# A change to a kernel

A Trainium2 kernel in raw Bass. Each change is traced through the code before it is run; then its result is given, and at the end why.

## The inputs

From the reference program:

~~~python
kernel_name = 'mk_adaln_ffn_d2_seqx_r4_6e709a'
~~~

The reference program's inputs, by name, type and shape:

~~~text
x: float32 [4, 512, 512]
fside_BxSxS_0: float32 [4, 512, 512]
cond_512: float32 [4, 128]
L0_cond_w: float32 [512]
L0_cond_u: float32 [512]
L0_ffn_router_w: float32 [512, 8]
L0_ffn_gate_w: float32 [8, 512, 512]
L0_ffn_up_w: float32 [8, 512, 512]
L0_ffn_down_w: float32 [8, 512, 512]
L0_ffn_shared_gate_w: float32 [512, 512]
L0_ffn_shared_up_w: float32 [512, 512]
L0_ffn_shared_down_w: float32 [512, 512]
L1_cond_w: float32 [512]
L1_cond_u: float32 [512]
L1_ffn_w1: float32 [2048, 512]
L1_ffn_w2: float32 [512, 2048]
~~~

## The kernel

This version passes the check below. Parts that the changes do not touch are left out, as marked.

~~~python
from contextlib import ExitStack
import concourse.bass as bass
from concourse import mybir
F32 = mybir.dt.float32
BF16 = mybir.dt.bfloat16
I32 = mybir.dt.int32
U32 = mybir.dt.uint32
ALU = mybir.AluOpType
ACT = mybir.ActivationFunctionType
AX = mybir.AxisListType
P = 128
FAR = 3.0e38
MAGIC = 12582912.0
EPS = 1e-5
TINY = 2.0 ** -60
class Steps:
    def __init__(self, eng, sem):
        self.eng, self.sem, self.base, self.n = eng, sem, 0, 0
    def mark(self, ins):
        self.n += 1
        ins.then_inc(self.sem, 1)
    def settle(self):
        self.eng.wait_ge(self.sem, self.base + self.n)
    def enter(self, i, per, first=0):
        self.start, self.per = self.base + self.n, per
        self.base, self.n = i * per + (self.start - first * per), 0
    def leave(self, count):
        assert self.n == self.per, (self.n, self.per)
        self.base, self.n = self.start + count * self.per, 0
def build(nc, x, xt, ft, cond, pvec, router, shared_w, expert_w, w1t, w2t, out, slot_rows, slot_out):
    B, KC, _, T = xt.shape
    C = KC * P
    TD = cond.shape[1]
    E = expert_w.shape[0]
    F = expert_w.shape[4]
    FF = w1t.shape[2]
    KF = F // P
    KG = FF // P
    TQ = T // P
    NT = B * TQ
    NCH = B * KC
    NS = NT + E - 1
    NU = 2 * NT
    WE = 3 * KC * F
    W = T + 1
    FIRST = 4
    STEPS_A = NT + FIRST + 1
    REST = 2
# ... lines 49 to 55 left out
    def chunk_at(z):
        if z < NCH:
            return z
        n = z - REST
        return n if NCH <= n < 2 * NCH else None
    def ytok_tiles(k):
        b, c = k // 4, k % 4
        if b == B - 1:
            return [4 * b + q for q in ((0,), (1, 2, 3), (), ())[c]]
        return [k]
    def units_of(s):
        if s < 8:
            return [2 * s, 2 * s + 1]
        return [u for u in range(3 * s - 26, 3 * s - 23) if u < NU] if s >= 14 else []
    def ratios_of(s):
        return [s] if s < 2 else [2 * s - 2, 2 * s - 1] if s < 4 else [s + 2] if s + 2 < NCH else []
    def wbuf(u):
        return (u % 2, u // 2) if u < NT else (u % 4, (u - NT) // 4 + (NT // 2 if u % 4 < 2 else 0))
    def w_rows(u):
        return w2t[:, u, :] if u < NT else w1t[:, (u - NT) // 4, (u - NT) % 4 * 512:((u - NT) % 4 + 1) * 512]
    with ExitStack() as ctx:
        def sb(name, shape, dt=F32):
            return ctx.enter_context(nc.sbuf_tensor(name, shape, dt))
        def sem(name):
            return ctx.enter_context(nc.semaphore(name))
# ... lines 81 to 85 left out
        yslot = region[:, 0:2 * KC * T].rearrange("p (a t) -> p a t", t=T)
        shT = region[:, 2 * KC * T:4 * KC * T].rearrange("p (a k t) -> p a k t", a=2, k=KF)
        w1flat = region[:, 0:2 * KC * T].bitcast(BF16)
        w2flat = region[:, 2 * KC * T:4 * KC * T].bitcast(BF16)
        w1T = w1flat.rearrange("p (k f) -> p k f", k=KC)
        w2T = w2flat.rearrange("p (g c) -> p g c", g=KG)
        wexp = sb("wexp", [P, 2 * WE])
        wsh = wexp[:, WE:2 * WE].rearrange("p (m k f) -> p m k f", m=3, k=KC)
        kT = sb("kT", [P, 2, T])
        ex = sb("ex", [P, 2, 2, T])
# ... lines 96 to 100 left out
        wraw = [tx[:, 0, :], tx[:, 1, :], ex[:, 0, 0, :], ex[:, 0, 1, :]]
        work = sb("work", [P, 11, 512])
        gtanh = work[:, 0, :]
        gt1 = work[:, 1, :]
        hE = [work[:, 2, :], work[:, 3, :]]
        zero = work[:, 3, :]
        xe = work[:, 4:6, :]
        wstat_in = work[:, 4:6, :]
        xeT = work[:, 6:8, :].rearrange("p a (k t) -> p a k t", k=KC)
        rt = work[:, 6:8, :].rearrange("p a (k t) -> p (a k) t", t=NT * E)
        heT = work[:, 8, :].rearrange("p (k t) -> p k t", k=KC)
        rs = work[:, 8, 0:240].rearrange("p (k s) -> p k s", k=10)
        oE = work[:, 9:11, :]
        cmp3 = work[0:1, 9, 0:384].rearrange("p (a s e) -> p a s e", a=2, e=8)
        tabf = work[0:1, 9, 384:480].rearrange("p (a s) -> p a s", a=3)
        lgT = work[:, 9, :]
        upper = work[:, 10, 0:P]
        cnd = work[:, 0, :].rearrange("p (b t) -> p b t", b=B)
        ident = sb("ident", [P, P])
        identb = sb("identb", [P, P], BF16)
        ones = sb("ones", [P, P])
        iota_e = sb("iota_e", [P, E])
        iota_j = sb("iota_j", [P, NT])
        iota_s = sb("iota_s", [P, 24])
        sign_e = sb("sign_e", [P, E])
        par = sb("par", [P, 4, KC])
        tf = sb("tf", [P, B])
        dhalf = sb("dhalf", [P, B])
# ... lines 129 to 152 left out
        bank = [ctx.enter_context(nc.psum_tensor(f"bank{i}", [P, 512], F32)) for i in range(8)]
        GPS = bank[0:2]
        UPS = bank[2:4]
        DPS, YPS, CPS, MPS = bank[4:8]
        XPS = MPS
        HTP = UPS[1]
        decp = CPS[:, 0:2 * KC * B].rearrange("p (a b) -> p a b", b=B)
        s_const = sem("s_const")
        s_par = sem("s_par")
# ... lines 162 to 199 left out
        s_u = sem("s_u")
# ... lines 201 to 204 left out
        s_dn = sem("s_dn")
# ... lines 206 to 218 left out
        s_ehtr = sem("s_ehtr")
        s_ehT = sem("s_ehT")
        s_eo = sem("s_eo")
        s_oe = sem("s_oe")
        s_ost = [sem("s_ost0"), sem("s_ost1")]
        s_filled = sem("s_filled")
        s_rtr = sem("s_rtr")
        s_rev = sem("s_rev")
        s_wr = [sem(f"s_wr{j}") for j in range(4)]
        s_wrnd = sem("s_wrnd")
# ... lines 229 to 233 left out
        s_rnd1 = sem("s_rnd1")
        s_q1 = sem("s_q1")
        s_q1tr = sem("s_q1tr")
        s_q1T = [sem("s_q1T0"), sem("s_q1T1")]
        s_q1Ta = sem("s_q1Ta")
        s_hh = sem("s_hh")
        s_gelu = sem("s_gelu")
        s_y1 = sem("s_y1")
        s_amax = sem("s_amax")
        s_rnd = sem("s_rnd")
        s_q2 = sem("s_q2")
        s_q2T = [sem("s_q2T0"), sem("s_q2T1")]
        s_out = sem("s_out")
        s_fin = sem("s_fin")
        s_store = [sem("s_store0"), sem("s_store1")]
        s_vstep = sem("s_vstep")
        s_gstep = sem("s_gstep")
        s_astep = sem("s_astep")
        N_CONST = 17
        def late(a, n):
            return wexp[:, a * 512:(a + n) * 512]
        gel = late(0, 8).rearrange("p (a f) -> p a f", a=2)
        t1 = late(8, 2).rearrange("p (a c) -> p a c", a=2)
        y1 = late(10, 1)
        q1 = late(11, 1).bitcast(BF16).rearrange("p (a c) -> p a c", a=2)
        q1T = late(12, 1).bitcast(BF16).rearrange("p (a k t) -> p a k t", a=2, k=KC)
        q2 = late(13, 4).bitcast(BF16).rearrange("p (a f) -> p a f", a=2)
        q2T = late(17, 4).bitcast(BF16).rearrange("p (a g t) -> p a g t", a=2, g=KG)
        fin = late(21, 2).rearrange("p (a c) -> p a c", a=2)
        HPS = bank[0:4]
        OPS = bank[4:6]
        QPS = bank[6][:, :].bitcast(BF16)
        def down_bank(m):
            return YPS if m % 2 else DPS
        def gated_in(z):
            k = z - FIRST
            if not 0 <= k < NT or k % 4 == 3:
                return []
            return [k, k + 1] if k % 4 == 2 else [k]
        def route_1(dve, st, v_):
            def one(ins):
                st.mark(ins)
                st.settle()
            t_e = [P, NT, E]
            f = lambda k: rt[:, k, :].rearrange("p (t e) -> p t e", e=E)
# ... lines 279 to 289 left out
            def one(ins):
                st.mark(ins)
                st.settle()
# ... lines 293 to 333 left out
            dve.sem_inc(s_tab, 1)
        block = ctx.enter_context(nc.Block())
        @block.sync
        def _(sp):
            def k_load(n):
                if n >= 2:
                    sp.wait_ge(s_num, n - 1)
                sp.dma_start(kT[:, n % 2], f_v[n % NCH]).then_inc(s_k[n % 2], 16)
            def x_load(n):
                if n >= 2:
                    sp.wait_ge(s_gm, n - 1)
                sp.dma_start(tx[:, n % 2], xt_v[n]).then_inc(s_x[n % 2], 16)
            k_load(0)
            sp.dma_start(par[:, :, :], pvec).then_inc(s_par, 16)
            k_load(1)
            x_load(0)
            x_load(1)
            sp.dma_start(rw[:, :, :], router).then_inc(s_rw, 16)
            for n in range(NCH + 4):
                if n >= 2:
                    k_load(n)
                if 2 <= n < NCH:
                    x_load(n)
                if n < NCH:
                    for j, w in enumerate((w_rows(NT + n), w_rows(n))):
                        if n >= 1:
# ... lines 360 to 368 left out
                if NCH - 4 <= n < NCH:
                    for s in range(NT + 2 * (n - NCH + 4), min(NT + 2 * (n - NCH + 4) + 2, NS)):
                        sp.dma_start(moe_v[s], zero).then_inc(s_zero, 16)
            def matrix(e, m):
                if e:
                    sp.wait_ge(s_wl[m], 16 * e)
                dst = wexp[:, (e % 2) * WE:(e % 2 + 1) * WE].rearrange("p (m k f) -> p m k f", m=3, k=KC)
                sp.dma_start(dst[:, m], expert_w[e, m]).then_inc(s_wl[m], 16)
            def rounds_of(e, row, first):
                return sp.value_load(tabi[0:1, row, e:e + 1], min_val=first + 1, max_val=first + NS)
            for e in range(E):
# ... lines 380 to 386 left out
                if e == 1:
                    sp.wait_ge(s_u, NT)
                if e >= 2:
                    sp.wait_ge(s_u, rounds_of(e - 2, 3, NT))
                matrix(e, 1)
                if e == 1:
# ... lines 393 to 399 left out
            for a in range(2):
                sp.wait_ge(s_ost[a], stored[a])
                sp.sem_inc(s_filled, 1)
            def turn_1(t):
                sp.wait_ge(s_q1, t + 1)
                sp.wait_ge(s_hh, 4 * (t - 1))
                sp.dma_start(q1T[:, t % 2], q1[:, t % 2], transpose=True).then_inc(s_q1T[t % 2], 16)
            def turn_2(t):
                sp.wait_ge(s_q2, 2 * t + 2)
                if t >= 2:
                    sp.wait_ge(s_out, t - 1)
                sp.dma_start(q2T[:, t % 2], q2[:, t % 2], transpose=True).then_inc(s_q2T[t % 2], 16)
            def store(t):
                sp.wait_ge(s_fin, t + 1)
                sp.dma_start(out_v[t], fin[:, t % 2]).then_inc(s_store[t % 2], 16)
            for t in range(NT):
                if t + 2 < NT:
                    turn_1(t + 2)
                if t >= 1:
                    turn_2(t - 1)
                if t >= 4:
                    store(t - 4)
            turn_2(NT - 1)
            for t in range(NT - 4, NT):
                store(t)
            for a in range(2):
                sp.wait_ge(s_store[a], 16 * NT // 2)
                sp.wait_ge(s_ost[a], 16 * ((NS + 1 - a) // 2))
        @block.gpsimd
        def _(pool):
            st = Steps(pool, s_gstep)
            g = nc.gpsimd
            g.iota(rowid[:], pattern=[[P, NT]], base=0, channel_multiplier=1).then_inc(s_const, 1)
            g.memset(ident[:], 0.0).then_inc(s_const, 1)
            g.memset(ones[:], 1.0).then_inc(s_const, 1)
# ... lines 435 to 440 left out
            g.iota(iota_e[:], pattern=[[1, E]], base=-E, channel_multiplier=0,
                   allow_small_or_imprecise_dtypes=True).then_inc(s_const, 1)
            g.iota(iota_j[:], pattern=[[P, NT]], base=0, channel_multiplier=0,
                   allow_small_or_imprecise_dtypes=True).then_inc(s_const, 1)
            g.iota(iota_s[:], pattern=[[1, 24]], base=0, channel_multiplier=0,
                   allow_small_or_imprecise_dtypes=True).then_inc(s_const, 1)
            g.iota(sign_e[:], pattern=[[0, E // 2], [-2, 2]], base=1, channel_multiplier=0,
                   allow_small_or_imprecise_dtypes=True).then_inc(s_const, 1)
            g.memset(magic[:], MAGIC).then_inc(s_const, 1)
            g.memset(nmagic[:], -MAGIC).then_inc(s_const, 1)
            g.memset(half[:], 0.5).then_inc(s_const, 1)
            pool.wait_ge(s_const, 5)
            g.tensor_copy(identb[:], ident[:]).then_inc(s_const, 1)
            g.tensor_tensor(out=sel[:], in0=ident[:, 0:E], in1=ident[:, 32:32 + E], op=ALU.add).then_inc(s_const, 1)
            for j in (2, 3):
                pool.wait_ge(s_const, N_CONST + j - 4)
                g.tensor_tensor(out=sel[:], in0=sel[:], in1=ident[:, 32 * j:32 * j + E], op=ALU.add).then_inc(s_const, 1)
            def guards(n):
                p, l, c = n % 2, n // NCH, n % KC
                if n < NCH + 4:
                    pool.wait_ge(s_k[p], 16 * (n // 2 + 1))
                else:
                    pool.wait_ge(s_kp[p], 16 * ((n - NCH - 4) // 2 + 1))
                if n >= 2:
                    pool.wait_ge(s_den, n - 1)
                    pool.wait_ge(s_euv, n - 1)
                    pool.wait_ge(s_src, n - 1)
                g.tensor_scalar(ex[:, p, 0], kT[:, p], 30.0, -FAR, ALU.min, ALU.max).then_inc(s_grd, 1)
                g.tensor_scalar(ex[:, p, 1], kT[:, p], u30[:, l, c:c + 1], -FAR, ALU.min, ALU.max).then_inc(s_grd, 1)
            def sources(n):
                p = n % 2
                pool.wait_ge(s_src, n + 1)
                if n >= 1:
                    pool.wait_ge(s_fwd, 2 * n)
                g.tensor_tensor(out=src[:, 1], in0=src[:, 0], in1=kT[:, p], op=ALU.mult).then_inc(s_pre, 1)
            def bonus(n):
                p = n % 2
                pool.wait_ge(s_exp, n + 1)
                pool.wait_ge(s_pre, n + 1)
                g.tensor_tensor(out=kT[:, p], in0=ex[:, p, 1], in1=kT[:, p], op=ALU.mult).then_inc(s_euv, 1)
            def numerator(n):
                pool.wait_ge(s_hn, n + 1)
                pool.wait_ge(s_euv, n + 1)
                g.tensor_tensor(out=h_num, in0=h_num, in1=kT[:, n % 2], op=ALU.add).then_inc(s_num, 1)
            def gated(n):
                pool.wait_ge(s_num, n + 1)
                pool.wait_ge(s_tx, n + 1)
                g.tensor_tensor(out=h_num, in0=h_num, in1=tx[:, n % 2], op=ALU.mult).then_inc(s_gm, 1)
            def k_load(n):
                pool.wait_ge(s_num, n - 1)
                g.dma_start(kT[:, n % 2], f_v[n % NCH]).then_inc(s_kp[n % 2], 16)
            def add_x(m):
                pool.wait_ge(s_dn, m + 1)
                g.indirect_dma_start(resid[:, m * C:(m + 1) * C], None, x_rows,
                                     bass.IndirectOffsetOnAxis(ap=rowid[:, m:m + 1], axis=0),
                                     compute_op=ALU.add).then_inc(s_resid, 16)
# ... lines 497 to 509 left out
            def scatter(t):
                pool.wait_ge(s_ytok, t + 1)
                g.indirect_dma_start(slot_rows[:, :], bass.IndirectOffsetOnAxis(ap=pos[:, t:t + 1], axis=0),
                                     ytok[:, t * C:(t + 1) * C], None).then_inc(s_scat, 16)
            pool.wait_ge(s_par, 16)
            pool.wait_ge(s_u30, 1)
            guards(0)
            sources(0)
            bonus(0)
            for z in range(STEPS_A):
# ... lines 520 to 532 left out
                if z == NCH + 1:
                    pool.wait_ge(s_zero, 16 * (NS + 1 + E - 1))
                    pool.wait_ge(s_pos, 1)
                    for t in range(NT):
# ... lines 537 to 574 left out
        def _(act):
            a_ = nc.scalar.activation
            def exps(n):
                p, l, c = n % 2, n // NCH, n % KC
                act.wait_ge(s_grd, 2 * n + 1)
                a_(ex[:, p, 0], ex[:, p, 0], ACT.Exp).then_inc(s_ek, 1)
                act.wait_ge(s_grd, 2 * n + 2)
                a_(ex[:, p, 1], ex[:, p, 1], ACT.Exp, bias=par[:, 2 + l, c:c + 1]).then_inc(s_exp, 1)
            def source(n):
                l, b, c = n // NCH, n // KC % B, n % KC
                act.wait_ge(s_ek, n + 1)
                if n >= 1:
                    act.wait_ge(s_fwd, 2 * n - 1)
                a_(src[:, 0], ex[:, n % 2, 0], ACT.Copy, scale=cee[:, l * KC + c, b:b + 1]).then_inc(s_src, 1)
            def gates(n):
                p, b = n % 2, n // KC
                act.wait_ge(s_x[p], 16 * (n // 2 + 1))
                a_(tx[:, p], tx[:, p], ACT.Tanh, scale=0.5).then_inc(s_th, 1)
                act.wait_ge(s_th, n + 1)
                a_(tx[:, p], tx[:, p], ACT.Identity, scale=osh[:, b:b + 1], bias=osh[:, b:b + 1]).then_inc(s_tx, 1)
            def squares(n):
                for j in range(2):
                    act.wait_ge(s_ws[j], 16 * (n + 1))
                    a_(wstat_in[:, j], wstat_in[:, j], ACT.Square, accum_out=wstat[:, j, n:n + 1]).then_inc(s_stat, 1)
            def gate_tanh(k):
                act.wait_ge(s_g, k + 1)
                if k:
                    act.wait_ge(s_gt, k)
                a_(gtanh, GPS[k % 2][:, :], ACT.Tanh, scale=0.5).then_inc(s_tanh, 1)
            def scores(b):
                t = slice(4 * b, 4 * b + 4)
                act.wait_ge(s_top, b + 1)
                a_(score[:, t], top[:, t], ACT.Tanh, scale=0.5).then_inc(s_sct, 1)
                act.wait_ge(s_sct, b + 1)
                a_(score[:, t], score[:, t], ACT.Identity, scale=0.5, bias=half[:, 0:1]).then_inc(s_score, 1)
            def logit_copy(b):
                act.wait_ge(s_lgmm, b + 1)
                if b:
                    act.wait_ge(s_lgtr, b)
                a_(lgT, MPS[:, :], ACT.Copy).then_inc(s_lgT, 1)
            def down_copy(m):
                act.wait_ge(s_down, m + 1)
                a_(resid[:, m * C:(m + 1) * C], down_bank(m)[:, :], ACT.Copy).then_inc(s_dn, 1)
            def ytok_copy(t):
                act.wait_ge(s_ytr, t + 1)
                act.wait_ge(s_score, t // 4 + 1)
                a_(ytok[:, t * C:(t + 1) * C], YPS[:, :], ACT.Copy, scale=score[:, t:t + 1]
                   ).then_inc(s_ytok, 1)
            def xe_load(s):
                if s >= 2:
                    act.wait_ge(s_xetr, s - 1)
                act.dma_start(xe[:, s % 2], rows_v[s]).then_inc(s_xe[s % 2], 16)
            def xe_copy(s):
                act.wait_ge(s_xetr, s + 1)
                if s >= 2:
                    act.wait_ge(s_u, NT + s - 1)
                a_(xeT[:, s % 2].rearrange("p k t -> p (k t)"), XPS[:, :], ACT.Copy).then_inc(s_xeT, 1)
            def he_copy(s):
                act.wait_ge(s_ehtr, s + 1)
                if s:
                    act.wait_ge(s_eo, s + 1)
                a_(heT.rearrange("p k t -> p (k t)"), HTP[:, :], ACT.Copy).then_inc(s_ehT, 1)
            def o_copy(s):
                p = s % 2
                act.wait_ge(s_eo, s + 2)
                if s >= 2:
                    act.wait_ge(s_ost[p], 16 * (s // 2))
                a_(oE[:, p], DPS[:, :], ACT.Copy).then_inc(s_oe, 1)
                act.wait_ge(s_oe, s + 1)
                act.dma_start(moe_v[s], oE[:, p]).then_inc(s_ost[p], 16)
            def r_out(j):
                b, c = j // KC, j % KC
                act.wait_ge(s_rtr, j + 1)
                if j == 0:
                    act.wait_ge(s_scat, 16 * NT)
                a_(r1tok[:, b * TQ * C:(b + 1) * TQ * C].rearrange("p (q c) -> p q c", q=TQ)[:, :, c * P:(c + 1) * P],
                   YPS[:, :].rearrange("p (q c) -> p q c", q=TQ), ACT.Copy, scale=osh[:, b:b + 1]).then_inc(s_rev, 1)
            def ternary(u):
                a, before = wbuf(u)
                act.wait_ge(s_wr[a], 16 * (before + 1))
                act.wait_ge(s_rms, 1)
                if u == NT:
                    act.wait_ge(s_rtr, NCH)
                a_(wraw[a], wraw[a], ACT.Identity, scale=wq[:, int(u < NT), 4:5], bias=magic[:, 0:1]
                   ).then_inc(s_wrnd, 1)
                act.wait_ge(s_wrnd, u + 1)
                i = u - NT
                dst = w2T[:, u, :] if u < NT else w1T[:, i // 4, i % 4 * 512:(i % 4 + 1) * 512]
                a_(dst, wraw[a], ACT.Sign, bias=nmagic[:, 0:1]).then_inc(s_tern, 1)
            act.dma_start(cnd, cond.unsqueeze(0).to_broadcast([P, B, TD])).then_inc(s_cnd, 16)
            act.wait_ge(s_par, 16)
            a_(ew[:], par[:, 0:2, :].rearrange("p a k -> p (a k)"), ACT.Exp).then_inc(s_tf, 1)
            act.wait_ge(s_tf, 2)
            a_(tf[:], dhalf[:], ACT.Tanh, scale=0.5).then_inc(s_tf, 1)
            a_(ew[:], ew[:], ACT.Exp, scale=-1.0).then_inc(s_tf, 1)
            act.wait_ge(s_dec, 1)
            exps(0)
            source(0)
            gates(0)
            act.wait_ge(s_const, N_CONST)
            for z in range(STEPS_A):
                n, k = chunk_at(z), z - FIRST
                nxt = n + 1 if n is not None and n != NCH - 1 else NCH if z == NCH else None
                c = k % 4
                done = k // 4 * 4
                if z == NCH + 3:
                    act.wait_ge(s_scat, 16 * NT)
                    act.wait_ge(s_stat, NU)
                    xe_load(0)
# ... lines 684 to 689 left out
                    xe_load(3)
                if 4 <= k < NT and c == 0:
                    down_copy(k - 2)
                if c in (1, 2) and 0 <= k < NT:
                    gate_tanh(k)
                if k == NT - 2:
# ... lines 696 to 703 left out
                if z < NCH:
                    squares(z)
                if 3 <= k < NT - 1 and c == 3:
                    down_copy(done + 1)
                if 0 <= k < NT and c == 0:
                    logit_copy(k // 4)
                    gate_tanh(k)
                if z + 1 < NCH:
                    gates(z + 1)
                if 0 <= k < NT and c == 0:
                    scores(k // 4)
                for t in ytok_tiles(k) if 0 <= k < NT and c < 3 else ():
                    ytok_copy(t)
                if 0 <= k < NT - 4 and c == 2:
                    gate_tanh(k + 1)
                    for t in ytok_tiles(k + 1):
                        ytok_copy(t)
                if z == NCH + FIRST:
                    down_copy(NT - 2)
                    down_copy(NT - 1)
                if z == NCH + 2:
                    act.wait_ge(s_sq, 1)
                    a_(wq[:, :, 1:2], wq[:, :, 0:1], ACT.Sqrt).then_inc(s_sq, 1)
            gate_tanh(NT)
            for s in range(NS):
                n = chunk_at(STEPS_A + s)
                if s:
                    o_copy(s - 1)
                if n is not None and n + 1 < 2 * NCH:
                    exps(n + 1)
                if s + 1 < NS:
                    gate_tanh(NT + s + 1)
                for j in ratios_of(s)[0:1]:
                    r_out(j)
                he_copy(s)
                if s + 2 < NS:
                    xe_copy(s + 2)
                for j in ratios_of(s)[1:]:
                    r_out(j)
                if s + 4 < NS:
                    xe_load(s + 4)
                if n is not None and n + 1 < 2 * NCH:
                    source(n + 1)
                for u in units_of(s):
                    ternary(u)
            a_(sc[:, 0, 15:16], half[:], ACT.Gelu)
            o_copy(NS - 1)
            def tanh_1(t):
                act.wait_ge(s_x1, t + 1)
                if t >= 2:
                    act.wait_ge(s_y1, t - 1)
                a_(t1[:, t % 2], resid[:, t * C:(t + 1) * C], ACT.Tanh, scale=0.5).then_inc(s_t1, 1)
            def gelu(t, j):
                act.wait_ge(s_hh, 4 * t + j + 1)
                if t >= 2 and j == 0:
                    act.wait_ge(s_q2, 2 * t - 2)
                a_(gel[:, t % 2, j * 512:(j + 1) * 512], HPS[j][:, :], ACT.Gelu,
                   scale=rsc1[:, t:t + 1]).then_inc(s_gelu, 1)
            def scale_2(t, h):
                a = t % 2
                act.wait_ge(s_amax, t + 1)
                a_(gel[:, a, h * 1024:(h + 1) * 1024], gel[:, a, h * 1024:(h + 1) * 1024], ACT.Identity,
                   scale=sc[:, a, 6:7], bias=magic[:, 0:1]).then_inc(s_rnd, 1)
            def scaled_1(t):
                act.wait_ge(s_sc1, t + 1)
                if t:
                    act.wait_ge(s_q1, t)
                a_(y1, r1tok[:, t * C:(t + 1) * C], ACT.Identity, scale=sc[:, t % 2, 1:2], bias=magic[:, 0:1]
                   ).then_inc(s_rnd1, 1)
            def q1T_copy(t):
                act.wait_ge(s_q1tr, t + 1)
                a_(q1T[:, t].rearrange("p k t -> p (k t)"), QPS[:, 0:512], ACT.Copy).then_inc(s_q1Ta, 1)
            tanh_1(0)
            tanh_1(1)
            scaled_1(0)
            tanh_1(2)
            q1T_copy(0)
            scaled_1(1)
            tanh_1(3)
            for t in range(NT + 1):
                if t < NT:
                    gelu(t, 0)
                    if t == 0:
                        q1T_copy(1)
                    gelu(t, 1)
                if t >= 1:
                    scale_2(t - 1, 0)
                if t + 2 < NT:
                    scaled_1(t + 2)
                if t < NT:
                    gelu(t, 2)
                if t >= 1:
                    scale_2(t - 1, 1)
                if t < NT:
                    gelu(t, 3)
                if t + 4 < NT:
                    tanh_1(t + 4)
        @block.tensor
        def _(pe):
            pe.sem_inc(s_eo, 1)
            pe.wait_ge(s_const, N_CONST)
            mm, tr = nc.tensor.matmul, nc.tensor.transpose
            def four(out, src_, idt, done):
                for q in range(4):
                    last = tr(out[:, q * P:(q + 1) * P], src_(q), idt)
                last.then_inc(done, 1)
            def r_tr(j):
                pe.wait_ge(s_yq, NCH + j + 1)
                if j == 0:
                    pe.wait_ge(s_dn, NT)
                    pe.wait_ge(s_ytok, NT)
                else:
                    pe.wait_ge(s_rev, j)
                four(YPS, lambda q: yslot[:, j % 8, q * P:(q + 1) * P], ident[:], s_rtr)
            def e_in(s):
                pe.wait_ge(s_xe[s % 2], 16 * (s // 2 + 1))
                if s >= 1:
                    pe.wait_ge(s_xeT, s)
                else:
                    pe.wait_ge(s_pos, 1)
                four(XPS, lambda q: xe[:, s % 2, q * P:(q + 1) * P], ident[:], s_xetr)
            def down(m):
                pe.wait_ge(s_h, 4 * (m // 4 + 1))
                if m >= 2:
                    pe.wait_ge(s_dn, m - 1)
                if m % 2:
                    pe.wait_ge(s_ytok, 4 * (m // 4 + 1))
                for j in range(KF):
                    last = mm(down_bank(m)[:, :], shT[:, m // 4 % 2, j, m % 4 * P:(m % 4 + 1) * P], wsh[:, 2, j, :],
                              start=j == 0, stop=j == KF - 1)
                last.then_inc(s_down, 1)
            def logits(b):
                if b == 0:
                    pe.wait_ge(s_rw, 16)
                else:
                    pe.wait_ge(s_lg, b)
                for j in range(KC):
                    last = mm(MPS[32 * j:32 * j + 32, :], rw[:, j, :], y0T[:, b % 2, j, :], start=True, stop=True)
                last.then_inc(s_lgmm, 1)
            def logit_rows(b):
                pe.wait_ge(s_lgT, b + 1)
                for q in range(TQ):
                    last = mm(MPS[:, q * E:(q + 1) * E], lgT[:, q * P:(q + 1) * P], sel[:], start=True, stop=True)
                last.then_inc(s_lgtr, 1)
            def y_tr(tiles):
                for t in tiles:
                    if t >= 1:
                        pe.wait_ge(s_ytok, t)
                    if t >= 4:
                        pe.wait_ge(s_dn, t // 4 * 4)
                    four(YPS, lambda j: y0T[:, t // 4 % 2, j, t % 4 * P:(t % 4 + 1) * P], ident[:], s_ytr)
            for k in range(NT):
# ... lines 856 to 865 left out
                for j in range(KC):
                    last = mm(GPS[k % 2][:, :], wsh[:, 0, j, c * P:(c + 1) * P], yb[:, j, :],
                              start=j == 0, stop=j == KC - 1)
                    if j == KC - 1:
                        last.then_inc(s_g, 1)
                if c == 0:
                    logit_rows(b)
# ... lines 873 to 876 left out
                for j in range(KC):
                    last = mm(UPS[k % 2][:, :], wsh[:, 1, j, c * P:(c + 1) * P], yb[:, j, :],
                              start=j == 0, stop=j == KC - 1)
                    if j == KC - 1:
                        last.then_inc(s_u, 1)
                y_tr(tiles[1:2])
                y_tr(tiles[2:])
# ... lines 884 to 886 left out
                if k == NCH - FIRST:
# ... lines 888 to 890 left out
                    mm(MPS[:, 128:256], upper, rt[:, 5, :], start=True, stop=True)
                    mm(MPS[:, 256:384], ones[:], rt[:, 5, :], start=True, stop=True).then_inc(s_cum, 1)
            down(NT - 4)
            pe.wait_ge(s_sq, 1)
# ... lines 895 to 898 left out
            down(NT - 1)
            def e_product(m_, ps, done, at, s):
                for k in range(KC):
                    last = mm(ps[:, :], xeT[:, s % 2, k, :], wexp[:, bass.ds(at + (m_ * KC + k) * F, F)],
                              start=k == 0, stop=k == KC - 1)
                last.then_inc(done, 1)
            def e_weights(s):
                return pe.value_load(tabi[0:1, 1, s:s + 1], min_val=0, max_val=WE)
            def e_loaded(s, m):
                pe.wait_ge(s_wl[m], pe.value_load(tabi[0:1, 0, s:s + 1], min_val=16, max_val=16 * E))
            def e_gate(s):
                at = e_weights(s)
                e_loaded(s, 0)
                pe.wait_ge(s_xeT, s + 1)
                pe.wait_ge(s_gt, NT + s - 1)
                e_product(0, GPS[s % 2], s_g, at, s)
            def e_up(s):
                at = e_weights(s)
                e_loaded(s, 1)
                pe.wait_ge(s_h, NT + s)
                e_product(1, UPS[0], s_u, at, s)
            def e_h(s):
                pe.wait_ge(s_h, NT + s + 1)
                pe.wait_ge(s_ehT, s) if s else pe.wait_ge(s_ytok, NT)
                four(HTP, lambda q: hE[s % 2][:, q * P:(q + 1) * P], ident[:], s_ehtr)
            def e_down(s):
                at = e_weights(s)
                e_loaded(s, 2)
                pe.wait_ge(s_ehT, s + 1)
                pe.wait_ge(s_oe, s) if s else pe.wait_ge(s_dn, NT)
                for j in range(KF):
                    last = mm(DPS[:, :], heT[:, j, :], wexp[:, bass.ds(at + (2 * KC + j) * F, F)],
                              start=j == 0, stop=j == KF - 1)
                last.then_inc(s_eo, 1)
            pe.wait_ge(s_tab, 1)
            e_gate(0)
            e_up(0)
            for s in range(NS):
                if s + 1 < NS:
                    e_gate(s + 1)
                for j in ratios_of(s)[0:1]:
                    r_tr(j)
                e_h(s)
                if s + 2 < NS:
                    e_in(s + 2)
                for j in ratios_of(s)[1:]:
                    r_tr(j)
                if s + 1 < NS:
                    e_up(s + 1)
                e_down(s)
            def q1_tr(t):
                pe.wait_ge(s_q1, t + 1)
                if t:
                    pe.wait_ge(s_q1Ta, t)
                four(QPS, lambda q: q1[:, t, q * P:(q + 1) * P], identb[:], s_q1tr)
            def hidden(t, j):
                if t < 2:
                    pe.wait_ge(s_q1Ta, t + 1)
                else:
                    pe.wait_ge(s_q1T[t % 2], 16 * (t // 2))
                if t:
                    pe.wait_ge(s_gelu, 4 * (t - 1) + j + 1)
                for k in range(KC):
                    last = mm(HPS[j][:, :], q1T[:, t % 2, k, :], w1T[:, k, j * 512:(j + 1) * 512],
                              start=k == 0, stop=k == KC - 1)
                last.then_inc(s_hh, 1)
            def result(t):
                pe.wait_ge(s_q2T[t % 2], 16 * (t // 2 + 1))
                if t >= 2:
                    pe.wait_ge(s_fin, t - 1)
                for g in range(KG):
                    last = mm(OPS[t % 2][:, :], q2T[:, t % 2, g, :], w2T[:, g, :], start=g == 0, stop=g == KG - 1)
                last.then_inc(s_out, 1)
            pe.wait_ge(s_tern, NU)
            for t in range(NT + 3):
                if t == 0:
                    q1_tr(0)
                if t < NT:
                    for j in range(4):
                        hidden(t, j)
                        if t == 0 and j == 1:
                            q1_tr(1)
                if t >= 3:
                    result(t - 3)
        @block.vector
        def _(dve):
            st = Steps(dve, s_vstep)
            v_ = nc.vector
            def small(ins):
                st.mark(ins)
                st.settle()
# ... lines 990 to 1013 left out
            def invert(n):
                dve.wait_ge(s_den, n + 1)
                v_.reciprocal(h_den, h_den).then_inc(s_rec, 1)
            def quotient(n):
                dve.wait_ge(s_rec, n + 1)
                j = n - NCH
                if j < 0:
                    dve.wait_ge(s_gm, n + 1)
                    if n // KC >= 2:
                        dve.wait_ge(s_u, 4 * (n // KC - 1))
                        dve.wait_ge(s_ytr, 4 * (n // KC - 1))
                else:
                    dve.wait_ge(s_num, n + 1)
                if 0 <= j < 8:
                    dve.wait_ge(s_u, NT - 4 + j // 4 * 4)
                    dve.wait_ge(s_ytr, NT - 4 + j // 4 * 4)
                elif j >= 8:
# ... lines 1031 to 1034 left out
            def gate_t(k):
                dve.wait_ge(s_tanh, k + 1)
                if k:
                    dve.wait_ge(s_h, k)
                v_.scalar_tensor_tensor(out=gt1, in0=gtanh, scalar=1.0, in1=GPS[k % 2][:, :],
                                        op0=ALU.add, op1=ALU.mult).then_inc(s_gt, 1)
            def hidden(k):
                b, c, s = k // 4, k % 4, k - NT
                dve.wait_ge(s_gt, k + 1)
                dve.wait_ge(s_u, k + 1)
                if s < 0:
                    dst = shT[:, b % 2, c, :]
                    if b >= 2:
                        dve.wait_ge(s_down, 4 * (b - 1))
                else:
# ... lines 1050 to 1052 left out
                    else:
                        dve.wait_ge(s_zero, 16 * (NS + 1 + E - 1))
                v_.scalar_tensor_tensor(out=dst, in0=gt1, scalar=0.5, in1=UPS[k % 2 if s < 0 else 0][:, :],
                                        op0=ALU.mult, op1=ALU.mult).then_inc(s_h, 1)
            def logits(b):
                t = slice(4 * b, 4 * b + 4)
                dve.wait_ge(s_lgtr, b + 1)
                v_.tensor_copy(lg[:, t, :].rearrange("p t e -> p (t e)"), MPS[:, 0:TQ * E]
                               ).then_inc(s_lg, 1)
                dve.wait_ge(s_lg, b + 1)
                v_.tensor_reduce(top[:, t], lg[:, t, :], AX.X, ALU.max).then_inc(s_top, 1)
            dve.wait_ge(s_par, 16)
            v_.tensor_scalar(u30[:, :, :], par[:, 2:4, :], -1.0, 30.0, ALU.mult, ALU.add).then_inc(s_u30, 1)
            dve.wait_ge(s_cnd, 16)
            v_.tensor_reduce(dhalf[:], cnd, AX.X, ALU.add).then_inc(s_tf, 1)
# ... lines 1068 to 1081 left out
            def route_in():
                dve.wait_ge(s_stat, NU)
                v_.tensor_reduce(wsum[:], wstat[:, :, :], AX.X, ALU.add).then_inc(s_wsum, 1)
                route_1(dve, st, v_)
# ... lines 1086 to 1138 left out
            S = lambda a, j: sc[:, a, j:j + 1]
            def scale_1(t):
                a = t % 2
                y = r1tok[:, t * C:(t + 1) * C]
                dve.wait_ge(s_y1, t + 1)
                small(v_.tensor_reduce(S(a, 0), y, AX.X, ALU.max, apply_absolute_value=True))
                small(v_.tensor_scalar(S(a, 0), S(a, 0), EPS, 1.0 / 127.0, ALU.max, ALU.mult))
                small(v_.reciprocal(S(a, 1), S(a, 0)))
                v_.tensor_scalar(rsc1[:, t:t + 1], S(a, 0), wq[:, 0, 5:6], None, ALU.mult).then_inc(s_sc1, 1)
            def round_1(t):
                a = t % 2
                dve.wait_ge(s_rnd1, t + 1)
                if t == 2 or t == 3:
                    dve.wait_ge(s_q1tr, t - 1)
                elif t >= 4:
                    dve.wait_ge(s_q1T[a], 16 * (t // 2 - 1))
                v_.tensor_scalar(q1[:, a], y1, MAGIC, 127.0, ALU.subtract, ALU.min).then_inc(s_q1, 1)
            def largest(t, h):
                a = t % 2
                dve.wait_ge(s_gelu, 4 * t + 2 * h + 2)
                st.mark(v_.tensor_reduce(S(a, 8 + h), gel[:, a, h * 1024:(h + 1) * 1024], AX.X, ALU.max,
                                         apply_absolute_value=True))
            def scale_of(t):
                a = t % 2
                st.settle()
                small(v_.tensor_tensor(out=S(a, 5), in0=S(a, 8), in1=S(a, 9), op=ALU.max))
                small(v_.tensor_scalar(S(a, 5), S(a, 5), EPS, 1.0 / 127.0, ALU.max, ALU.mult))
                st.mark(v_.tensor_scalar(rsc[:, t:t + 1], S(a, 5), wq[:, 1, 5:6], None, ALU.mult))
                v_.reciprocal(S(a, 6), S(a, 5)).then_inc(s_amax, 1)
            def round_2(t, h):
                a = t % 2
                dve.wait_ge(s_rnd, 2 * t + h + 1)
                if t >= 2:
                    dve.wait_ge(s_q2T[a], 16 * (t // 2))
                v_.tensor_scalar(q2[:, a, h * 1024:(h + 1) * 1024], gel[:, a, h * 1024:(h + 1) * 1024],
                                 MAGIC, 127.0, ALU.subtract, ALU.min).then_inc(s_q2, 1)
            def finish(t):
                a = t % 2
                dve.wait_ge(s_out, t + 1)
                if t >= 2:
                    dve.wait_ge(s_store[a], 16 * (t // 2))
                v_.scalar_tensor_tensor(out=fin[:, a], in0=OPS[a][:, :], scalar=rsc[:, t:t + 1],
                                        in1=resid[:, t * C:(t + 1) * C], op0=ALU.mult, op1=ALU.add
                                        ).then_inc(s_fin, 1)
            dve.wait_ge(s_eo, NS + 1)
            def product_1(t):
                r = r1tok[:, t * C:(t + 1) * C]
                dve.wait_ge(s_t1, t + 1)
                v_.scalar_tensor_tensor(out=r, in0=t1[:, t % 2], scalar=1.0, in1=r, op0=ALU.add, op1=ALU.mult
                                        ).then_inc(s_y1, 1)
# ... lines 1189 to 1200 left out
                    largest(t, 0)
                if 1 <= t <= NT:
                    round_2(t - 1, 0)
                if t + 2 < NT:
                    round_1(t + 2)
                if t >= 4:
                    finish(t - 4)
                if 1 <= t <= NT:
                    round_2(t - 1, 1)
                if t < NT:
                    largest(t, 1)
                    scale_of(t)
_INS = ['x', 'fside_BxSxS_0', 'cond_512', 'L0_cond_w', 'L0_cond_u', 'L0_ffn_router_w', 'L0_ffn_gate_w',
        'L0_ffn_up_w', 'L0_ffn_down_w', 'L0_ffn_shared_gate_w', 'L0_ffn_shared_up_w', 'L0_ffn_shared_down_w',
        'L1_cond_w', 'L1_cond_u', 'L1_ffn_w1', 'L1_ffn_w2']
def kernel(**inputs):
    import numpy as _np
    import concourse.bacc as _bacc
    from concourse import mybir as _mybir
    from concourse.bass_utils import run_bass_kernel_spmd as _run
    nc = _bacc.Bacc("TRN2", target_bir_lowering=False, num_devices=1)
    x, f, cond, w0, u0, router, gate, up, down, s_gate, s_up, s_down, w1c, u1c, w1, w2 = (
        _np.asarray(inputs[name]) for name in _INS)
    B, T, C = x.shape
    def rows(a):
        a = a.reshape(a.shape[:-2] + (a.shape[-2] // 128, 128, a.shape[-1]))
        return _np.moveaxis(a, -2, -3)
    def channels(a):
        return a.transpose(0, 2, 1).reshape(B, C // 128, 128, T)
    laid = {
# ... lines 1231 to 1233 left out
        "cond": cond,
        "pvec": _np.stack([v.reshape(-1, 128).T for v in (w0, w1c, u0, u1c)], 1),
        "router": _np.pad(rows(router), ((0, 0), (0, 0), (0, 24))),
        "shared_w": _np.stack([rows(m) for m in (s_gate, s_up, s_down)]),
# ... lines 1238 to 1242 left out
    for name, a in laid.items():
        a = _np.ascontiguousarray(a)
        arrays[f"in_{name}_dram"] = a
        args.append(nc.dram_tensor(f"in_{name}_dram", a.shape, _mybir.dt.from_np(a.dtype), kind="ExternalInput").ap())
    f32 = _mybir.dt.float32
    args.append(nc.dram_tensor("out_0_dram", x.shape, f32, kind="ExternalOutput").ap())
    slots = B * T + 128 * router.shape[1]
    args.append(nc.dram_tensor("slot_rows", (slots, C), f32, kind="Internal").ap())
    args.append(nc.dram_tensor("slot_out", (slots - 128, C), f32, kind="Internal").ap())
# ... lines 1252 to 1255 left out
~~~

## The check

Each version is built for the chip and then run in the instruction-level simulator with its race detector on. The run must end, and the outputs must be finite and agree with the reference within bounds. A version can fail by a data race, a semaphore race, a deadlock, NaN or inf, wrong values, a read of memory that it has not written, or a refusal by the build. The simulator fills memory that was never written with NaN and refuses most reads of bytes that still belong to an earlier tile.

## Change 1, to the kernel above

~~~diff
--- before.py
+++ after.py
@@ -110,6 +110,7 @@
         rt = work[:, 6:8, :].rearrange("p a (k t) -> p (a k) t", t=NT * E)
         heT = work[:, 8, :].rearrange("p (k t) -> p k t", k=KC)
         rs = work[:, 8, 0:240].rearrange("p (k s) -> p k s", k=10)
+        heT_last = work[:, 6 + (NS - 2) % 2, :].rearrange("p (k t) -> p k t", k=KC)
         oE = work[:, 9:11, :]
         cmp3 = work[0:1, 9, 0:384].rearrange("p (a s e) -> p a s e", a=2, e=8)
         tabf = work[0:1, 9, 384:480].rearrange("p (a s) -> p a s", a=3)
@@ -243,6 +244,10 @@
         s_rnd = sem("s_rnd")
         s_q2 = sem("s_q2")
         s_q2T = [sem("s_q2T0"), sem("s_q2T1")]
+        s_q2tr = sem("s_q2tr")
+        s_q2Ta = sem("s_q2Ta")
+        s_q2Tv = sem("s_q2Tv")
+        s_q2Tb = sem("s_q2Tb")
         s_out = sem("s_out")
         s_fin = sem("s_fin")
         s_store = [sem("s_store0"), sem("s_store1")]
@@ -263,6 +268,7 @@
         HPS = bank[0:4]
         OPS = bank[4:6]
         QPS = bank[6][:, :].bitcast(BF16)
+        Q2PS = [QPS, bank[7][:, :].bitcast(BF16), bank[0][:, :].bitcast(BF16)]
         def down_bank(m):
             return YPS if m % 2 else DPS
         def gated_in(z):
@@ -343,8 +349,8 @@
                 if n >= 2:
                     sp.wait_ge(s_gm, n - 1)
                 sp.dma_start(tx[:, n % 2], xt_v[n]).then_inc(s_x[n % 2], 16)
+            sp.dma_start(par[:, :, :], pvec).then_inc(s_par, 16)
             k_load(0)
-            sp.dma_start(par[:, :, :], pvec).then_inc(s_par, 16)
             k_load(1)
             x_load(0)
             x_load(1)
@@ -409,17 +415,25 @@
                 if t >= 2:
                     sp.wait_ge(s_out, t - 1)
                 sp.dma_start(q2T[:, t % 2], q2[:, t % 2], transpose=True).then_inc(s_q2T[t % 2], 16)
+            def half_turns_2(t):
+                for h in range(2):
+                    sp.wait_ge(s_q2, 2 * t + h + 1)
+                    if h == 0:
+                        sp.wait_ge(s_out, t - 1)
+                    sp.dma_start(q2T[:, t % 2, 8 * h:8 * h + 8], q2[:, t % 2, h * 1024:(h + 1) * 1024],
+                                 transpose=True).then_inc(s_q2Tb if h else s_q2T[t % 2], 16)
             def store(t):
                 sp.wait_ge(s_fin, t + 1)
                 sp.dma_start(out_v[t], fin[:, t % 2]).then_inc(s_store[t % 2], 16)
             for t in range(NT):
                 if t + 2 < NT:
                     turn_1(t + 2)
-                if t >= 1:
+                if 1 <= t < NT - 1:
                     turn_2(t - 1)
+                if t == NT - 1:
+                    half_turns_2(t - 1)
                 if t >= 4:
                     store(t - 4)
-            turn_2(NT - 1)
             for t in range(NT - 4, NT):
                 store(t)
             for a in range(2):
@@ -631,15 +645,18 @@
                 a_(xeT[:, s % 2].rearrange("p k t -> p (k t)"), XPS[:, :], ACT.Copy).then_inc(s_xeT, 1)
             def he_copy(s):
                 act.wait_ge(s_ehtr, s + 1)
-                if s:
+                if s == NS - 1:
+                    act.wait_ge(s_u, NT + NS)
+                elif s:
                     act.wait_ge(s_eo, s + 1)
-                a_(heT.rearrange("p k t -> p (k t)"), HTP[:, :], ACT.Copy).then_inc(s_ehT, 1)
+                to = heT if s < NS - 1 else heT_last
+                a_(to.rearrange("p k t -> p (k t)"), HTP[:, :], ACT.Copy).then_inc(s_ehT, 1)
             def o_copy(s):
                 p = s % 2
                 act.wait_ge(s_eo, s + 2)
                 if s >= 2:
                     act.wait_ge(s_ost[p], 16 * (s // 2))
-                a_(oE[:, p], DPS[:, :], ACT.Copy).then_inc(s_oe, 1)
+                a_(oE[:, p], (DPS if s < NS - 1 else YPS)[:, :], ACT.Copy).then_inc(s_oe, 1)
                 act.wait_ge(s_oe, s + 1)
                 act.dma_start(moe_v[s], oE[:, p]).then_inc(s_ost[p], 16)
             def r_out(j):
@@ -667,8 +684,8 @@
             act.wait_ge(s_tf, 2)
             a_(tf[:], dhalf[:], ACT.Tanh, scale=0.5).then_inc(s_tf, 1)
             a_(ew[:], ew[:], ACT.Exp, scale=-1.0).then_inc(s_tf, 1)
+            exps(0)
             act.wait_ge(s_dec, 1)
-            exps(0)
             source(0)
             gates(0)
             act.wait_ge(s_const, N_CONST)
@@ -727,6 +744,8 @@
             gate_tanh(NT)
             for s in range(NS):
                 n = chunk_at(STEPS_A + s)
+                if s == NS - 1:
+                    he_copy(s)
                 if s:
                     o_copy(s - 1)
                 if n is not None and n + 1 < 2 * NCH:
@@ -735,7 +754,8 @@
                     gate_tanh(NT + s + 1)
                 for j in ratios_of(s)[0:1]:
                     r_out(j)
-                he_copy(s)
+                if s < NS - 1:
+                    he_copy(s)
                 if s + 2 < NS:
                     xe_copy(s + 2)
                 for j in ratios_of(s)[1:]:
@@ -773,6 +793,12 @@
             def q1T_copy(t):
                 act.wait_ge(s_q1tr, t + 1)
                 a_(q1T[:, t].rearrange("p k t -> p (k t)"), QPS[:, 0:512], ACT.Copy).then_inc(s_q1Ta, 1)
+            def q2T_copy(blocks, count):
+                act.wait_ge(s_q2tr, count)
+                act.wait_ge(s_out, NT - 2)
+                g0, g1 = blocks
+                a_(q2T[:, 1, g0:g1].rearrange("p g t -> p (g t)"), Q2PS[g0 // 8][:, g0 % 8 * P:(g0 % 8 + g1 - g0) * P],
+                   ACT.Copy).then_inc(s_q2Ta, 1)
             tanh_1(0)
             tanh_1(1)
             scaled_1(0)
@@ -798,6 +824,8 @@
                     gelu(t, 3)
                 if t + 4 < NT:
                     tanh_1(t + 4)
+            q2T_copy((0, 8), 1)
+            q2T_copy((8, 12), 2)
         @block.tensor
         def _(pe):
             pe.sem_inc(s_eo, 1)
@@ -925,10 +953,18 @@
                 at = e_weights(s)
                 e_loaded(s, 2)
                 pe.wait_ge(s_ehT, s + 1)
-                pe.wait_ge(s_oe, s) if s else pe.wait_ge(s_dn, NT)
+                if s == 0:
+                    pe.wait_ge(s_dn, NT)
+                elif s < NS - 1:
+                    pe.wait_ge(s_oe, s)
+                else:
+                    pe.wait_ge(s_rev, NCH)
+                left = heT if s < NS - 1 else heT_last
                 for j in range(KF):
-                    last = mm(DPS[:, :], heT[:, j, :], wexp[:, bass.ds(at + (2 * KC + j) * F, F)],
-                              start=j == 0, stop=j == KF - 1)
+                    if s == NS - 2 and j == KF // 2:
+                        e_h(NS - 1)
+                    last = mm((DPS if s < NS - 1 else YPS)[:, :], left[:, j, :],
+                              wexp[:, bass.ds(at + (2 * KC + j) * F, F)], start=j == 0, stop=j == KF - 1)
                 last.then_inc(s_eo, 1)
             pe.wait_ge(s_tab, 1)
             e_gate(0)
@@ -938,7 +974,8 @@
                     e_gate(s + 1)
                 for j in ratios_of(s)[0:1]:
                     r_tr(j)
-                e_h(s)
+                if s < NS - 1:
+                    e_h(s)
                 if s + 2 < NS:
                     e_in(s + 2)
                 for j in ratios_of(s)[1:]:
@@ -962,11 +999,33 @@
                     last = mm(HPS[j][:, :], q1T[:, t % 2, k, :], w1T[:, k, j * 512:(j + 1) * 512],
                               start=k == 0, stop=k == KC - 1)
                 last.then_inc(s_hh, 1)
+            def q2_tr(h):
+                pe.wait_ge(s_q2, 2 * (NT - 1) + h + 1)
+                pe.wait_ge(s_gelu, 4 * NT)
+                for g in range(8):
+                    to = Q2PS[0] if h == 0 else Q2PS[1 + g // 4]
+                    at = g if h == 0 else g % 4
+                    last = tr(to[:, at * P:(at + 1) * P], q2[:, 1, (8 * h + g) * P:(8 * h + g + 1) * P], identb[:])
+                    if g == 7 or (h == 1 and g == 3):
+                        last.then_inc(s_q2tr, 1)
+            def second_half(t):
+                if t == NT - 2:
+                    q2_tr(0)
+                    pe.wait_ge(s_q2Tb, 16)
+                else:
+                    pe.wait_ge(s_q2Ta, 2)
+                    pe.wait_ge(s_q2Tv, 1)
             def result(t):
-                pe.wait_ge(s_q2T[t % 2], 16 * (t // 2 + 1))
+                if t < NT - 1:
+                    pe.wait_ge(s_q2T[t % 2], 16 * (t // 2 + 1))
+                else:
+                    q2_tr(1)
+                    pe.wait_ge(s_q2Ta, 1)
                 if t >= 2:
                     pe.wait_ge(s_fin, t - 1)
                 for g in range(KG):
+                    if t >= NT - 2 and g == 8:
+                        second_half(t)
                     last = mm(OPS[t % 2][:, :], q2T[:, t % 2, g, :], w2T[:, g, :], start=g == 0, stop=g == KG - 1)
                 last.then_inc(s_out, 1)
             pe.wait_ge(s_tern, NU)
@@ -1210,6 +1269,11 @@
                 if t < NT:
                     largest(t, 1)
                     scale_of(t)
+                if t == NT:
+                    dve.wait_ge(s_q2tr, 3)
+                    dve.wait_ge(s_out, NT - 2)
+                    v_.tensor_copy(q2T[:, 1, 12:16].rearrange("p g t -> p (g t)"), Q2PS[2][:, 0:512]
+                                   ).then_inc(s_q2Tv, 1)
 _INS = ['x', 'fside_BxSxS_0', 'cond_512', 'L0_cond_w', 'L0_cond_u', 'L0_ffn_router_w', 'L0_ffn_gate_w',
         'L0_ffn_up_w', 'L0_ffn_down_w', 'L0_ffn_shared_gate_w', 'L0_ffn_shared_up_w', 'L0_ffn_shared_down_w',
         'L1_cond_w', 'L1_cond_u', 'L1_ffn_w1', 'L1_ffn_w2']
~~~

### Trace

1. Hunks in order.
   - `heT_last`: a new view of `work[:, 6 + (NS - 2) % 2, :]`.
   - Four semaphores: `s_q2tr`, `s_q2Ta`, `s_q2Tv`, `s_q2Tb`.
   - `Q2PS`: banks 6, 7 and 0 seen as BF16.
   - SP: the `par` load goes before `k_load(0)`.
   - SP: `half_turns_2` replaces `turn_2(NT - 2)`; `turn_2(NT - 1)` is gone.
   - ACT: `he_copy` changes its last wait and target; `o_copy` reads YPS last; `exps(0)` precedes the `s_dec` wait; the last `he_copy` precedes `o_copy(s - 1)`; two `q2T_copy` calls close the stream.
   - PE: the last `e_down` uses YPS and `heT_last`, and `e_h(NS - 1)` sits inside `e_down(NS - 2)`; `q2_tr` and `second_half` are new, and `result` changes.
   - DVE: one `tensor_copy` at `t == NT`.

2. Sizes. `units_of` splits 16 units before s=8 and resumes at u=16; `w_rows` uses NT units for w2 and four per k for w1. This fits T=C=F=512, FF=2048, KC=KF=4, KG=16, B=4, E=8, so NT=16, NCH=16, NS=23, NU=32.

3. `par` swap. `s_par` and `s_k[0]` are separate semaphores, and every printed reader waits on its own. The DMA order carries no meaning.

4. `exps(0)` early. It waits `s_grd` 1 and 2 from pool's `guards(0)`, which needs `s_k[0]`, `s_par` and `s_u30`. DVE gives `s_u30` right after `s_par`. Could `guards(0)` depend on `s_dec`? Its n=0 path has no other wait, so there is no cycle. The bias reads `par`, covered by ACT's own `s_par` wait. `source(0)`, which reads `cee`, stays behind `s_dec`.

5. `heT_last` is `work[:, 7]`, since (23-2)%2 = 1: it aliases `xeT[:, 1]`, last filled for s=21. `he_copy(22)` waits `s_u` ≥ 39. There are 16 shared up-products plus one per round, so 39 is `e_up(22)` complete. PE matmuls complete in program order as the Trainium skill's TensorE page states, so `e_gate(21)` and `e_up(21)` have finished reading slot 1. `xeT` for 22 is slot 0, `work[:, 6]`, untouched. `xe_copy(21)` ran on ACT at s=19 and its result was consumed by PE before `s_u` reached 39. The old `s_eo` wait protected `heT` from `e_down(21)`; the new target is another row, so losing it is harmless.

6. `e_h(22)` inside `e_down(21)` at j=2. It waits `s_h` ≥ 39 and `s_ehT` ≥ 22. The latter is already needed by `e_down(21)`. The former is DVE `hidden(38)`, which needs `s_gt` 39 and `s_u` 39. `e_up(22)` is issued in iteration 21 before `e_down(21)`. `gate_tanh(38)` on ACT at s=21 follows `o_copy(20)`, which wants `s_eo` 22, given by `e_down(20)`. Nothing printed in that chain needs `e_down(21)`; part of `hidden` and the DVE loop is left out. The transposes go to HTP, bank 3, while the open group is in DPS, bank 4. Per the Trainium skill's PSUM page, a clear touches only the output's own bank, so the sums survive. HTP was emptied by `he_copy(21)`, which `s_ehT` 22 proves.

7. ACT at s=22: `he_copy(22)` waits `s_ehtr` 23, from inside `e_down(21)`, then gives `s_ehT` 23. Next `o_copy(21)` waits `s_eo` 23. Could PE sit waiting on this? The rest of `e_down(21)` needs nothing from ACT, and `e_down(22)` waits `s_ehT` 23 and `s_rev` 16. `r_out(15)` comes at s=13 and gives 16. No cycle.

8. YPS as last target. `s_rev` 16 proves bank 5 is read out. `o_copy(21)` reads bank 4 while PE writes bank 5: different banks. `o_copy(22)` waits `s_eo` 24 and reads YPS. Later `result(1)` overwrites bank 5, but its `q2T` derives from `scale_2(1)`, behind ACT's `act.wait_ge(s_oe, 23)`. The `late` views over `wexp` are first written by ACT after `o_copy(22)` or by DVE after `s_eo` ≥ 24, so the last down-product has read its weights.

9. `half_turns_2(14)`. Half 0 waits `s_q2` 29 and `s_out` 13, half 1 waits 30. `s_out` 13 means `result(12)` has released `q2T[:, 0]`. Half 0 is the eighth increment of `s_q2T[0]`: 128, exactly `result(14)`'s 16*(7+1). `round_2(14, 0)` wants 112 and precedes it, and `round_2(14, 1)` comes behind that wait on DVE, so the counts cannot mix. Half 1 has its own `s_q2Tb`, waited at 16. Both transposes are on SP, one stream in the skill's sense. A [128, 1024] source into [128, 8, 128] has the same form as the 512- and 2048-wide turns.

10. `q2_tr(0)`, inside `result(14)` at g=8, waits `s_q2` 31 and `s_gelu` 64. Eight 128-column BF16 transposes fill 2048 bytes of bank 6. Its old content was read by `q1T_copy(1)`, proven by `s_q1Ta` 2 before `hidden(1, 0)`. The open sum is in OPS[0], bank 4. `s_q2tr` becomes 1.

11. `q2_tr(1)`, at the head of `result(15)`, waits `s_q2` 32. g 0..3 go to bank 7 (count 2), g 4..7 to bank 0 (count 3). Bank 7 was last read by `xe_copy(22)`, which PE observed through `s_xeT` 23. Bank 0 was last read by `gelu(15, 0)`, covered by `s_gelu` 64. ACT reads bank 6 after count 1 and bank 7 after count 2, while PE is on other banks; DVE reads bank 0 after 3. No two engines share a bank. Pieces are even and word-aligned, which the BF16 transpose rule asks for.

12. Destination `q2T[:, 1]`. The earlier reader is `result(13)`; both copies wait `s_out` 14. ACT writes blocks 0:8 and 8:12, DVE 12:16: all sixteen. `Q2PS[1]` is read from column 0, matching `at = g % 4`. `result(15)` waits `s_q2Ta` 1 before g=0, then `s_q2Ta` 2 and `s_q2Tv` 1 at g=8. Every byte is written before it is read.

13. Deadlock at the tail. DVE at t=16: `round_2(15, 0)`, `finish(12)`, `round_2(15, 1)`, then the wait for `s_q2tr` 3. `result(14)` needs `s_fin` 13, that is `finish(12)`, already past. Reaching 3 also needs `s_q2Tb`, from SP after `s_q2` 30, given at DVE t=15. Does `result(15)` want `s_fin` 14 before its transposes? No: `q2_tr(1)` precedes that wait, so DVE passes, copies, and then runs `finish(13)` on `s_out` 14 and `store(11)`. SP issues `store(11)` right after the half turns. ACT's copies follow `scale_2(15, 1)`, so `s_q2` 32 does not wait on them. The chain ends.

14. Removed `turn_2(15)`: its `s_q2T[1]` = 128 was awaited only by the old `result(15)`. `round_2(15)` wants 112, given by `turn_2(13)`.

15. Weighing. No printed fault was found. The riskiest new access is the write of `heT_last` over `xeT[:, 1]`, closed by `act.wait_ge(s_u, NT + NS)`. Next is the DVE wait on `s_q2tr` 3, closed by `q2_tr(1)` standing before the `s_fin` wait. Residual risk lies in the left-out DVE lines around `hidden`. The forecast is a pass.

Verdict before the run: it passes the check (chance of passing: 85 in 100).

### Result

The version passed the check. It also gave the right result on a Trainium2 chip.

## Why change 1 passed

A near version failed with a semaphore race:

~~~text
SemaphoreRace: PE (I-7612) waits for semaphore $200 s_q2T0 >= 128, which can be met by SP (I-579) (incremented it to 128) and also by SP (I-581) (incremented it to 144): on hardware the wait may pass after either.
~~~

From that version to this one (the hunks that bear on the fault; 3 others are left out):

~~~diff
--- before.py
+++ after.py
@@ -248,4 +248,5 @@
         s_q2Ta = sem("s_q2Ta")
         s_q2Tv = sem("s_q2Tv")
+        s_q2Tb = sem("s_q2Tb")
         s_out = sem("s_out")
         s_fin = sem("s_fin")
@@ -421,5 +422,5 @@
                         sp.wait_ge(s_out, t - 1)
                     sp.dma_start(q2T[:, t % 2, 8 * h:8 * h + 8], q2[:, t % 2, h * 1024:(h + 1) * 1024],
-                                 transpose=True).then_inc(s_q2T[t % 2], 16)
+                                 transpose=True).then_inc(s_q2Tb if h else s_q2T[t % 2], 16)
             def store(t):
                 sp.wait_ge(s_fin, t + 1)
@@ -1000,13 +1002,15 @@
             def q2_tr(h):
                 pe.wait_ge(s_q2, 2 * (NT - 1) + h + 1)
-                if h == 0:
-                    pe.wait_ge(s_out, NT - 2)
+                pe.wait_ge(s_gelu, 4 * NT)
                 for g in range(8):
-                    last = tr(Q2PS[h][:, g * P:(g + 1) * P], q2[:, 1, (8 * h + g) * P:(8 * h + g + 1) * P], identb[:])
-                last.then_inc(s_q2tr, 1)
+                    to = Q2PS[0] if h == 0 else Q2PS[1 + g // 4]
+                    at = g if h == 0 else g % 4
+                    last = tr(to[:, at * P:(at + 1) * P], q2[:, 1, (8 * h + g) * P:(8 * h + g + 1) * P], identb[:])
+                    if g == 7 or (h == 1 and g == 3):
+                        last.then_inc(s_q2tr, 1)
             def second_half(t):
                 if t == NT - 2:
                     q2_tr(0)
-                    pe.wait_ge(s_q2T[t % 2], 16 * (t // 2 + 2))
+                    pe.wait_ge(s_q2Tb, 16)
                 else:
                     pe.wait_ge(s_q2Ta, 2)
~~~

The easiest break was the completion count of the split transpose. `half_turns_2(14)` starts two DMAs, and the second waits only for `s_q2` 30, not for the first to land. `result(14)` begins with `s_q2T[0]` ≥ 16*(14//2+1) = 128, which must mean that blocks 0 to 7 have arrived.

In the near version both halves raised `s_q2T[t % 2]`, so `s_q2T0` could go to 128 by one half and 144 by the other. The message names exactly that: PE's wait for 128 can be met by SP I-579 and also by I-581. The Trainium skill's DMA page states the rule: engines finish independently, so two DMAs in flight on one semaphore can fill each other's count.

Here `.then_inc(s_q2Tb if h else s_q2T[t % 2], 16)` leaves one DMA to bring 112 to 128, and `pe.wait_ge(s_q2Tb, 16)` in `second_half` covers the other before g = 8. The earlier turns on `s_q2T0` are safe because half 0 waits `sp.wait_ge(s_out, t - 1)`, that is 13: `result(12)` had already waited for 112.

The near diff also moves the bank split and the `s_out`/`s_gelu` waits. The near message says nothing about those.

The trace in hindsight. The forecast was right. Step 9 decided it: half 0 is the eighth increment of `s_q2T[0]`, 128, and half 1 has its own semaphore waited at 16. Step 15 ranked other places as riskiest, but step 9 had closed this one.

Step 8 is false in "first written by ACT after `o_copy(22)` or by DVE": `q2T` lies in those views, and SP's `turn_2(0)` and `turn_2(1)` write it first. They wait for `s_q2` 2 and 4, raised by DVE after `s_eo` 24, so the conclusion holds.

Steps 6 and 13 rested on left-out parts of `hidden` and the DVE loop; the passing run settles that no deadlock lay there in the simulator, and the chip run gave the right result.

To carry over. When one DMA is split into two that may be in flight together, check that a wait on the old count cannot be filled by the second half; if it can, give each in-flight half its own semaphore and wait for each before its blocks are read, or wait for the full count of both before any block is read.
